# A change to a kernel

A Trainium2 kernel in Tile for eight cores. Each change is traced through the code before it is run; then its result is given, and at the end why.

## The reference

~~~python
import numpy as np
import jax
import jax.numpy as jnp
def _softmax(x, axis=-1):
    return jax.nn.softmax(x, axis=axis)
def _gelu(x):
    return jax.nn.gelu(x, approximate=True)
def _silu(x):
    return jax.nn.silu(x)
def _sigmoid(x):
    return jax.nn.sigmoid(x)
def _layernorm(x, axis=-1, eps=1e-05):
    m = jnp.mean(x, axis=axis, keepdims=True)
    v = jnp.var(x, axis=axis, keepdims=True)
    return (x - m) / jnp.sqrt(v + eps)
def _scatter_add(tgt, idx, src, axis=0):
    return tgt.at[idx].add(src)
def _segment_sum(src, seg, n):
    return jax.ops.segment_sum(src, seg, n)
kernel_name = 'mk_cond_seq_d1_seqx_r4_0f0baf'
def setup_float32(seed: int=0):
    np.random.seed(seed)
    _w = jnp.asarray
    def _rec_inputs():
        import jax
        import jax.numpy as jnp
        _rk = jax.random.key(0)
        x = -0.0003482 + 1 * jax.random.normal(jax.random.fold_in(_rk, 1), (2, 1024, 288), jnp.float32)
        _lenS = 1024 - jax.random.randint(jax.random.fold_in(_rk, 7), (2,), 0, max(1, 1024 // 4) + 1, jnp.int32)
        _lenS2 = 1024 - jax.random.randint(jax.random.fold_in(_rk, 8), (2,), 0, max(1, 1024 // 4) + 1, jnp.int32)
        cond_1152 = -0.00342701 + 1.00097 * jax.random.normal(jax.random.fold_in(_rk, 11), (2, 288), jnp.float32)
        return (x, cond_1152)
    x, cond_1152 = _rec_inputs()
    def _L0_cond_setup():
        import jax, jax.numpy as jnp
        import numpy as np
        B, T, D, H = (64, 64, 288, 16)
        HD = D // H
        EPS = 1e-06
        def _ln(x):
            mu = jnp.mean(x, axis=-1, keepdims=True)
            var = jnp.var(x, axis=-1, keepdims=True)
            return (x - mu) * jax.lax.rsqrt(var + EPS)
        def _modulate(x, shift, scale):
            return x * (1.0 + scale[:, None, :]) + shift[:, None, :]
        def _attn(x, Wq, Wk, Wv, Wp, bp):
            b, t, d = x.shape
            q = (x @ Wq).reshape(b, t, H, HD).transpose(0, 2, 1, 3)
            k = (x @ Wk).reshape(b, t, H, HD).transpose(0, 2, 1, 3)
            v = (x @ Wv).reshape(b, t, H, HD).transpose(0, 2, 1, 3)
            scores = jnp.einsum('bhqd,bhkd->bhqk', q, k) / np.sqrt(HD)
            mask = jnp.triu(jnp.ones((t, t), bool), k=1)
            scores = jnp.where(mask, -jnp.inf, scores)
            w = jax.nn.softmax(scores, axis=-1)
            ctx = jnp.einsum('bhqk,bhkd->bhqd', w, v).transpose(0, 2, 1, 3).reshape(b, t, d)
            return ctx @ Wp + bp
        def _mlp(x, W1, b1, W2, b2):
            return jax.nn.silu(x @ W1 + b1) @ W2 + b2
        key = jax.random.key(0)
        ks = jax.random.split(key, 12)
        s = lambda fan_in: 1.0 / np.sqrt(fan_in)
        return {'x': jax.random.normal(ks[0], (B, T, D), jnp.float32), 'c': jax.random.normal(ks[1], (B, D), jnp.float32), 'Wq': jax.random.normal(ks[2], (D, D), jnp.float32) * s(D), 'Wk': jax.random.normal(ks[3], (D, D), jnp.float32) * s(D), 'Wv': jax.random.normal(ks[4], (D, D), jnp.float32) * s(D), 'Wp': jax.random.normal(ks[5], (D, D), jnp.float32) * s(D), 'bp': jnp.zeros((D,), jnp.float32), 'W1': jax.random.normal(ks[6], (D, 4 * D), jnp.float32) * s(D), 'b1': jnp.zeros((4 * D,), jnp.float32), 'W2': jax.random.normal(ks[7], (4 * D, D), jnp.float32) * s(4 * D), 'b2': jnp.zeros((D,), jnp.float32), 'Wa': jax.random.normal(ks[8], (D, 6 * D), jnp.float32) * s(D), 'ba': jnp.zeros((6 * D,), jnp.float32)}
    _L0_cond_all = _L0_cond_setup()
    _L0_cond_in = {k: v for k, v in _L0_cond_all.items() if k in ('Wq', 'Wk', 'Wv', 'Wp', 'bp', 'W1', 'b1', 'W2', 'b2', 'Wa', 'ba')}
    del _L0_cond_all
    return {'x': x, 'cond_1152': cond_1152, 'L0_cond_Wq': _L0_cond_in['Wq'], 'L0_cond_Wk': _L0_cond_in['Wk'], 'L0_cond_Wv': _L0_cond_in['Wv'], 'L0_cond_Wp': _L0_cond_in['Wp'], 'L0_cond_bp': _L0_cond_in['bp'], 'L0_cond_W1': _L0_cond_in['W1'], 'L0_cond_b1': _L0_cond_in['b1'], 'L0_cond_W2': _L0_cond_in['W2'], 'L0_cond_b2': _L0_cond_in['b2'], 'L0_cond_Wa': _L0_cond_in['Wa'], 'L0_cond_ba': _L0_cond_in['ba']}
def reference_float32(x, cond_1152, L0_cond_Wq, L0_cond_Wk, L0_cond_Wv, L0_cond_Wp, L0_cond_bp, L0_cond_W1, L0_cond_b1, L0_cond_W2, L0_cond_b2, L0_cond_Wa, L0_cond_ba):
    import jax
    import jax.numpy as jnp
    def _L0_cond_ref(x, c, Wq, Wk, Wv, Wp, bp, W1, b1, W2, b2, Wa, ba):
        import jax, jax.numpy as jnp
        import numpy as np
        B, T, D, H = (64, 64, 288, 16)
        HD = D // H
        EPS = 1e-06
        def _ln(x):
            mu = jnp.mean(x, axis=-1, keepdims=True)
            var = jnp.var(x, axis=-1, keepdims=True)
            return (x - mu) * jax.lax.rsqrt(var + EPS)
        def _modulate(x, shift, scale):
            return x * (1.0 + scale[:, None, :]) + shift[:, None, :]
        def _attn(x, Wq, Wk, Wv, Wp, bp):
            b, t, d = x.shape
            q = (x @ Wq).reshape(b, t, H, HD).transpose(0, 2, 1, 3)
            k = (x @ Wk).reshape(b, t, H, HD).transpose(0, 2, 1, 3)
            v = (x @ Wv).reshape(b, t, H, HD).transpose(0, 2, 1, 3)
            scores = jnp.einsum('bhqd,bhkd->bhqk', q, k) / np.sqrt(HD)
            mask = jnp.triu(jnp.ones((t, t), bool), k=1)
            scores = jnp.where(mask, -jnp.inf, scores)
            w = jax.nn.softmax(scores, axis=-1)
            ctx = jnp.einsum('bhqk,bhkd->bhqd', w, v).transpose(0, 2, 1, 3).reshape(b, t, d)
            return ctx @ Wp + bp
        def _mlp(x, W1, b1, W2, b2):
            return jax.nn.silu(x @ W1 + b1) @ W2 + b2
        mod = jax.nn.silu(c) @ Wa + ba
        sh_msa, sc_msa, g_msa, sh_mlp, sc_mlp, g_mlp = jnp.split(mod, 6, axis=1)
        x = x + g_msa[:, None, :] * _attn(_modulate(_ln(x), sh_msa, sc_msa), Wq, Wk, Wv, Wp, bp)
        x = x + g_mlp[:, None, :] * _mlp(_modulate(_ln(x), sh_mlp, sc_mlp), W1, b1, W2, b2)
        return x
    x = _L0_cond_ref(x, cond_1152, L0_cond_Wq, L0_cond_Wk, L0_cond_Wv, L0_cond_Wp, L0_cond_bp, L0_cond_W1, L0_cond_b1, L0_cond_W2, L0_cond_b2, L0_cond_Wa, L0_cond_ba)
    return x
_drawn_inputs = setup_float32
def setup_float32(seed=0):
    import zlib
    import numpy as np
    out = dict(_drawn_inputs(seed))
    spreads = {'L0_cond_bp': (0.0, 0.1),
     'L0_cond_b1': (0.0, 0.1),
     'L0_cond_b2': (0.0, 0.1),
     'L0_cond_ba': (0.0, 0.1)}
    factors = {}
    for name, (base, spread) in spreads.items():
        noise = np.random.default_rng([zlib.crc32(name.encode()), seed]).standard_normal(out[name].shape)
        drawn = base * np.exp(spread * noise) if base else spread * noise
        out[name] = jnp.asarray(drawn.astype(out[name].dtype))
    for name, factor in factors.items():
        out[name] = (out[name] * factor).astype(out[name].dtype)
    return out
def setup_inputs():
    return {k: jnp.asarray(v).astype(jnp.bfloat16) for k, v in setup_float32(0).items()}
def reference(**inputs):
    out = reference_float32(**{k: v.astype(jnp.float32) for k, v in inputs.items()})
    return jax.tree.map(lambda v: v.astype(jnp.bfloat16), out)
~~~

## The kernel

This version passes the check below.

~~~python
from contextlib import ExitStack
import numpy as np
import ml_dtypes
import concourse.bass as bass
from concourse import mybir
from concourse.libnrt import (
    PhysicalAddress,
    get_dma_mask_from_physical,
    logical_to_physical_core_id,
)
BF = mybir.dt.bfloat16
F32 = mybir.dt.float32
ACT = mybir.ActivationFunctionType
ALU = mybir.AluOpType
POOL = mybir.EngineType.Pool
BRANCHING = [
    mybir.EngineType.PE,
    mybir.EngineType.Activation,
    mybir.EngineType.DVE,
    mybir.EngineType.Pool,
]
RL_MIN, RL_MAX = 1e-20, 1e25
T, D, H, HD, HID = 1024, 288, 16, 18, 1152
VW = HD + 1
NC3 = 3
CW = 96
EPS = 1e-6
SCALE = 1.0 / float(np.sqrt(HD))
GROUP = [list(range(8))]
def _diagonal_unit(m0, q0):
    unit = [(m0 + i, q0 + 32 * i, 32, 32 * i) for i in range(4)]
    off = 128
    for i in range(3):
        unit.append((m0 + i, q0 + 32 * i + 32, 96 - 32 * i, off))
        off += 96 - 32 * i
    return unit
UNITS = {
    "A": _diagonal_unit(0, 0),
    "B1": [(m, 128, 128, 128 * m) for m in range(4)],
    "B2": _diagonal_unit(4, 128),
}
UCOLS = {"A": 320, "B1": 512, "B2": 320}
def input_shard_spec():
    return {
        "x": ("core_a", None, None),
        "cond_1152": ("core_a", None),
    }
def _constants():
    ident = np.eye(128, dtype=np.float32)
    sel = np.zeros((128, 4), np.float32)
    for h in range(4):
        sel[32 * h + HD, h] = 1.0
    base = np.concatenate([ident, sel], axis=1).astype(ml_dtypes.bfloat16)
    p = np.arange(128)[:, None]
    c = np.arange(32)[None, :]
    masks = []
    for j in range(4):
        m = (4 * c + j >= 4 * (p % 32) + p // 32).astype(np.float32)
        masks.append(np.tile(m, (1, 4)))
    return base, np.stack(masks).astype(ml_dtypes.bfloat16)
def heads_view(w, off, n=4):
    a = w[:, off : off + 32]
    return bass.AP(a.tensor, a.offset, [a.ap[0], (HD, n), (1, 32)])
def kernel(tc, ins, outs):
    nc = tc.nc
    x = ins["x"]
    out = outs[0]
    base_np, masks_np = _constants()
    base_d = nc.inline_tensor(base_np, name="const_base")
    masks_d = nc.inline_tensor(masks_np, name="const_masks")
    W = lambda k: ins["L0_cond_" + k]
    with tc.sbuf_pool(name="sb", bufs=1) as sb, tc.sbuf_pool(
        name="wk", bufs=2
    ) as wk, tc.manual_schedule():
        front = ExitStack()
        ps_f = front.enter_context(tc.psum_pool(name="ps_f", bufs=8, reuse_waits="tile"))
        def fmisc(shape, dt, nm):
            return ps_f.tile(shape, dt, name=nm, tag="f")
        ccol = sb.tile([CW, NC3], BF, name="ccol")
        nc.scalar.dma_start(
            out=ccol[:], in_=ins["cond_1152"][0, :].rearrange("(c p) -> p c", p=CW)
        )
        base = sb.tile([128, 132], BF, name="base")
        nc.gpsimd.dma_start(out=base[:], in_=base_d[:, :])
        ident = base[:, 0:128]
        sel4 = base[:, 128:132]
        wa = sb.tile([CW + 1, NC3, 6 * D], BF, name="wa")
        wa_d = W("Wa").rearrange("(c p) n -> p c n", p=CW)
        pid = nc.sync.partition_id()
        j = pid % 4
        xin = sb.tile([128, 2, D], BF, name="xin")
        xr = x[0, :, :].rearrange("(i f) d -> i f d", f=4)
        nc.sync.dma_start(
            out=xin[:],
            in_=xr[:, bass.ds(j, 1), :].rearrange("(t p) o d -> p (t o) d", p=128),
        )
        nc.sync.dma_start(out=wa[0:CW, :, 0 : 2 * D], in_=wa_d[:, :, 0 : 2 * D])
        nc.scalar.dma_start(
            out=wa[CW : CW + 1, 2, :], in_=W("ba").rearrange("(o n) -> o n", o=1)
        )
        WPAD = NC3 * D + 16
        wqd = sb.tile([CW, WPAD], BF, name="wqd")
        wkd = sb.tile([CW, WPAD], BF, name="wkd")
        wv = sb.tile([CW, NC3, D], BF, name="wv")
        def load_qk(t, nm):
            nc.sync.dma_start(
                out=t[:, 0 : NC3 * D].rearrange("p (c n) -> p c n", c=NC3),
                in_=W(nm).rearrange("(c p) n -> p c n", p=CW),
            )
        load_qk(wkd, "Wk")
        nc.sync.dma_start(
            out=wa[0:CW, :, 3 * D : 5 * D], in_=wa_d[:, :, 3 * D : 5 * D]
        )
        nc.sync.dma_start(out=wv[:], in_=W("Wv").rearrange("(c p) n -> p c n", p=CW))
        load_qk(wqd, "Wq")
        for c0 in (2 * D, 5 * D):
            nc.sync.dma_start(out=wa[0:CW, :, c0 : c0 + D], in_=wa_d[:, :, c0 : c0 + D])
        mask = sb.tile([128, 4, 32], BF, name="mask")
        nc.sync.dma_start(
            out=mask[:].rearrange("p a b -> p (a b)"),
            in_=masks_d[bass.ds(j, 1), :, :].rearrange("o p c -> p (o c)"),
        )
        v_all = sb.tile([128, 8 * H * VW + 16], BF, name="v_all")
        nc.vector.memset(v_all[:, 8 * H * VW :], 0.0)
        zz = sb.tile([128, 512], BF, name="zz")
        nc.vector.memset(zz[:].bitcast(F32), 0.0)
        warm = sb.tile([128, 1], F32, name="warm")
        nc.vector.memset(warm[:], 0.0)
        nc.scalar.activation(warm[:], warm[:], ACT.Tanh)
        vl = sb.tile([128, 2, H, VW], BF, name="vl")
        nc.vector.memset(vl[:], 1.0)
        wp = sb.tile([128, 4, D], BF, name="wp")
        nc.vector.memset(wp[:].rearrange("p a b -> p (a b)").bitcast(F32), 0.0)
        nc.vector.memset(wkd[:, NC3 * D :], 0.0)
        nc.vector.memset(wqd[:, NC3 * D :], 0.0)
        scol = sb.tile([CW + 1, NC3], BF, name="scol")
        nc.vector.memset(scol[CW : CW + 1, :], 1.0)
        xmt = [sb.tile([CW + 1, NC3, 128], BF, name=f"xmt{q}") for q in range(2)]
        for q in range(2):
            nc.vector.memset(xmt[q][CW : CW + 1, 2, :], 1.0)
        neghalf = sb.tile([128, 2], F32, name="neghalf")
        nc.gpsimd.memset(neghalf[:], -0.5)
        wp_d = W("Wp").rearrange("(g h d) n -> h d g n", g=4, h=4, d=HD)
        for h in range(4):
            nc.sync.dma_start(out=wp[32 * h : 32 * h + HD, :, :], in_=wp_d[h])
        bpb = sb.tile([128, D], BF, name="bpb")
        b2b = sb.tile([128, D], BF, name="b2b")
        nc.sync.dma_start(
            out=bpb[:], in_=W("bp").rearrange("(o n) -> o n", o=1).broadcast_to([128, D])
        )
        nc.sync.dma_start(
            out=b2b[:], in_=W("b2").rearrange("(o n) -> o n", o=1).broadcast_to([128, D])
        )
        w2 = sb.tile([128, 9, D], BF, name="w2")
        w1 = sb.tile([CW + 1, NC3, HID], BF, name="w1")
        kt_all = sb.tile([128, 2, 2, 4, 2, 128], BF, name="kt_all")
        nc.gpsimd.memset(
            kt_all[:].rearrange("p a b c d e -> p (a b c d e)").bitcast(F32), 0.0
        )
        gath = [sb.tile([128, 2, 4, D], BF, name=f"gath{q}") for q in range(2)]
        note = sb.tile([16, 2, 8, 32], BF, name="note")
        ktl = sb.tile([128, 2, 2, 2, 128], BF, name="ktl")
        qt = sb.tile([128, 4, 256], BF, name="qt")
        ol = [sb.tile([128, D], BF, name=f"ol{q}") for q in range(2)]
        def kk(c):
            return CW + 1 if c == 2 else CW
        def ln_stats(src, n, nm):
            st = wk.tile([128, n, 6], F32, name="st" + nm)
            mv = wk.tile([128, n, 2], F32, name="mv" + nm)
            rs = wk.tile([128, n], F32, name="rs" + nm)
            for t in range(n):
                nc.vector.bn_stats(st[:, t, :], src[:, t, :])
            for t in range(n):
                nc.vector.bn_aggr(mv[:, t, :], st[:, t, :])
            nc.vector.tensor_scalar_add(rs[:], mv[:, :, 1], EPS)
            nc.gpsimd.tensor_tensor(rs[:], rs[:], neghalf[:, 0:n], ALU.pow)
            return mv, rs
        def ln_apply(src, n, dst, mv, rs):
            for t in range(n):
                nc.vector.tensor_scalar(
                    dst[:, t, :], src[:, t, :], mv[:, t, 0:1], rs[:, t : t + 1],
                    ALU.subtract, ALU.mult,
                )
        def transpose_chunk(src, n, c, alloc):
            pt = alloc([CW, n * 128], BF, f"pt{c}")
            for t in range(n):
                nc.tensor.transpose(
                    pt[:, t * 128 : (t + 1) * 128],
                    src[:, t, c * CW : (c + 1) * CW],
                    ident,
                )
            return pt
        def modulate(pt, dst, mod, c, act=True):
            sc = mod[:, 3 + c : 4 + c]
            sh = mod[:, c : c + 1]
            if c == 1 and act:
                nc.scalar.activation(
                    dst[0:CW, c, :], pt[:], ACT.Identity, bias=sh, scale=sc
                )
            else:
                nc.vector.tensor_scalar(
                    dst[0:CW, c, :], pt[:], sc, sh, ALU.mult, ALU.add
                )
        def mod_cols(dst, o0, n, nm, alloc):
            pt = alloc([CW, n], F32, nm)
            for o in range(n):
                for c in range(NC3):
                    nc.tensor.matmul(
                        pt[:, o : o + 1],
                        lhsT=wa[0 : kk(c), c, (o0 + o) * CW : (o0 + o + 1) * CW],
                        rhs=scol[0 : kk(c), c : c + 1],
                        start=(c == 0),
                        stop=(c == 2),
                    )
            return dst, pt
        def mod_evacuate(dst, pt):
            nc.vector.tensor_copy(out=dst[:, 0:3], in_=pt[:, 0:3])
            nc.vector.tensor_scalar_add(dst[:, 3:6], pt[:, 3:6], 1.0)
        def keep_warm(n, pz):
            for _ in range(n):
                nc.tensor.matmul(
                    pz[:], lhsT=zz[:, 0:128], rhs=zz[:], start=True, stop=True
                )
        for count in (3, 3, 2, 2):
            keep_warm(count, fmisc([128, 512], F32, "pz"))
        with tc.collective(
            replica_groups=GROUP,
            shared_outs=[kt_all[:], v_all[:], gath[0][:], gath[1][:], note[:]],
            sems=10,
        ) as cc:
            th0 = sb.tile([CW, NC3], F32, name="th0")
            nc.scalar.activation(th0[:], ccol[:], ACT.Tanh, scale=0.5)
            nc.vector.tensor_scalar(th0[:], th0[:], 1.0, 0.5, ALU.add, ALU.mult)
            nc.vector.tensor_mul(scol[0:CW, :], th0[:], ccol[:])
            sbc = sb.tile([CW + 1, NC3, 128], BF, name="sbc")
            nc.vector.tensor_copy(
                out=sbc[:], in_=scol[:].unsqueeze(2).to_broadcast([CW + 1, NC3, 128])
            )
            mod1 = sb.tile([CW, 6], F32, name="mod1")
            xh = sb.tile([128, 2, D], BF, name="xh")
            mv, rs = ln_stats(xin, 2, "a")
            wkp = sb.tile([CW, NC3, 4, 128], BF, name="wkp")
            wqp = sb.tile([CW, NC3, 4, 128], BF, name="wqp")
            def widen(dst, src):
                for c in range(NC3):
                    nc.vector.tensor_copy(
                        out=dst[:, c].rearrange("p g (h d) -> p (g h) d", d=32),
                        in_=heads_view(src, c * D, 16),
                    )
            widen(wkp, wkd)
            made = mod_cols(mod1, 0, 6, "pmod1", fmisc)
            ln_apply(xin, 2, xh, mv, rs)
            mod_evacuate(*made)
            keep_warm(3, fmisc([128, 512], F32, "pz"))
            xm = sb.tile([CW, NC3, 256], BF, name="xm")
            pts = [transpose_chunk(xh, 2, c, fmisc) for c in range(NC3)]
            for c in range(NC3):
                modulate(pts[c], xm, mod1, c)
            mod2 = sb.tile([CW, 6], F32, name="mod2")
            made = mod_cols(mod2, 9, 6, "pmod2", fmisc)
            def project(w, g, dst, act, alloc=fmisc):
                ps = alloc([128, 256], F32, "pp")
                if len(dst.shape) == 3:
                    ev = ps[:].rearrange("p (a b) -> p a b", a=2)
                else:
                    ev = ps[:]
                for c in range(NC3):
                    nc.tensor.matmul(
                        ps[:], lhsT=w[:, c, g], rhs=xm[:, c, :],
                        start=(c == 0), stop=(c == 2),
                    )
                if act:
                    nc.scalar.copy(out=dst, in_=ev)
                else:
                    nc.vector.tensor_copy(out=dst, in_=ev)
            for g in range(2):
                project(wkp, g, ktl[:, :, 0, g], g == 1)
            mod_evacuate(*made)
            widen(wqp, wqd)
            for t in range(2):
                pv = fmisc([128, D], F32, "pv")
                for c in range(NC3):
                    nc.tensor.matmul(
                        pv[:],
                        lhsT=xm[:, c, t * 128 : (t + 1) * 128],
                        rhs=wv[:, c, :],
                        start=(c == 0),
                        stop=(c == 2),
                    )
                dst = vl[:, t, :, 0:HD]
                srcv = pv[:].rearrange("p (h d) -> p h d", d=HD)
                if t == 0:
                    nc.vector.tensor_copy(out=dst, in_=srcv)
                else:
                    nc.scalar.copy(out=dst, in_=srcv)
            for g in range(2):
                project(wqp, g, qt[:, g], g % 2 == 1)
            for g in range(2):
                project(wkp, 2 + g, ktl[:, :, 1, g], True)
            def phys(arm, rank):
                return logical_to_physical_core_id(
                    arm.logical - arm.logical % 8 + rank, arm.node_id_4, trn_type="TRN2"
                )
            def send_peers(arm, sem, pieces):
                r = arm.logical % 8
                ranks = [(r & 4) | ((r + 1 + k) & 3) for k in range(4)]
                for rk in ranks:
                    ph = phys(arm, rk)
                    pa = PhysicalAddress.from_phys(ph, node_id=arm.node_id_4)
                    cc.remote_dma_fused(
                        [
                            bass.RemoteDMATransfer(
                                dma_engine_mask=get_dma_mask_from_physical(
                                    int(arm) % 128, ph
                                ),
                                pieces=[
                                    (
                                        [bass.Src(src)],
                                        [
                                            bass.Dst(
                                                dst, rid=pa.rid, pnc=pa.pnc,
                                                write_sem=sem.sem,
                                            )
                                        ],
                                    )
                                    for src, dst in pieces
                                ],
                            )
                        ],
                        local_sem=cc.sems[7],
                    )
            def k_pieces(me, half, gp):
                return [
                    (
                        ktl[32 * h : 32 * h + HD, half, gp].rearrange("p a b -> p (a b)"),
                        kt_all[32 * h : 32 * h + HD, half, gp, me].rearrange(
                            "p a b -> p (a b)"
                        ),
                    )
                    for h in range(4)
                ]
            def v_piece(me, m):
                return (
                    vl[32 * (m % 4) : 32 * (m % 4) + 32, m // 4].rearrange(
                        "p h d -> p (h d)"
                    ),
                    v_all[32 * me : 32 * me + 32, m * H * VW : (m + 1) * H * VW],
                )
            for arm in tc.SwitchCoreId([POOL], n=128):
                me = arm.logical % 4
                send_peers(arm, cc.sems[0], k_pieces(me, 0, 0))
                send_peers(arm, cc.sems[1], [v_piece(me, m) for m in range(4)])
                send_peers(arm, cc.sems[2], k_pieces(me, 0, 1))
                send_peers(arm, cc.sems[3], k_pieces(me, 1, 0) + k_pieces(me, 1, 1))
                send_peers(arm, cc.sems[4], [v_piece(me, m) for m in range(4, 8)])
            nc.gpsimd.dma_start(out=w2[:], in_=W("W2").rearrange("(c p) n -> p c n", p=128))
            nc.gpsimd.dma_start(out=w1[0:CW], in_=W("W1").rearrange("(c p) n -> p c n", p=CW))
            nc.gpsimd.dma_start(
                out=w1[CW : CW + 1, 2, :], in_=W("b1").rearrange("(o n) -> o n", o=1)
            )
            HALF = 4 * H * VW
            cc.wait_inc(cc.sems[0], 64, acquire=[kt_all[:, 0, 0]])
            cc.wait_inc(cc.sems[1], 64, acquire=[v_all[:, 0:HALF]])
            cc.wait_inc(cc.sems[2], 64, acquire=[kt_all[:, 0, 1]])
            cc.wait_inc(cc.sems[3], 64, acquire=[kt_all[:, 1]])
            cc.wait_inc(cc.sems[4], 64, acquire=[v_all[:, HALF:]])
            kt = sb.tile([128, 2, 2, 8, 4, 32], BF, name="kt")
            def reorder(gp, half):
                for g2 in range(2):
                    m0 = 4 * half
                    nc.vector.tensor_copy(
                        out=kt[:, gp, g2, m0 : m0 + 4].rearrange("p m j i -> p j m i"),
                        in_=kt_all[:, half, gp, :, g2].rearrange(
                            "p j (m i) -> p j m i", m=4
                        ),
                    )
            reorder(0, 0)
            front.close()
            attn = ExitStack()
            ps_s = attn.enter_context(
                tc.psum_pool(name="ps_s", bufs=3, reuse_waits="tile")
            )
            ps_c = attn.enter_context(
                tc.psum_pool(name="ps_c", bufs=1, reuse_waits="tile")
            )
            ps_m = attn.enter_context(
                tc.psum_pool(name="ps_m", bufs=1, reuse_waits="tile")
            )
            def misc(shape, dt, nm):
                return ps_m.tile(shape, dt, name=nm, tag="misc")
            def big(shape, dt, nm):
                return ps_s.tile(shape, dt, name=nm, tag="s")
            wps = sb.tile([128, 4, D], BF, name="wps")
            xb = sb.tile([128, 2, D], F32, name="xb")
            b2g = sb.tile([128, D], F32, name="b2g")
            w2s = sb.tile([128, 9, D], BF, name="w2s")
            gh = sb.tile([128, D], BF, name="gh")
            def gate(col, nm):
                pg = misc([128, D], F32, nm)
                for c in range(NC3):
                    nc.tensor.matmul(
                        pg[:],
                        lhsT=sbc[0 : kk(c), c, :],
                        rhs=wa[0 : kk(c), c, col : col + D],
                        start=(c == 0),
                        stop=(c == 2),
                    )
                return pg
            def gated_weights():
                p1 = gate(2 * D, "g_msa")
                yield
                g1 = sb.tile([128, D], BF, name="g1")
                nc.vector.tensor_copy(out=g1[:], in_=p1[:])
                bg = sb.tile([128, D], F32, name="bg")
                nc.gpsimd.tensor_mul(bg[:], g1[:], bpb[:])
                nc.gpsimd.tensor_add(
                    xb[:], xin[:], bg[:].unsqueeze(1).to_broadcast([128, 2, D])
                )
                cc.wait_inc(
                    cc.sems[7], 20 * 16, acquire_for_writing=[ktl[:], vl[:]],
                    block_collective=True,
                )
                nc.gpsimd.tensor_mul(
                    wps[:], wp[:], g1[:].unsqueeze(1).to_broadcast([128, 4, D])
                )
                yield
                p2 = gate(5 * D, "g_mlp")
                yield
                g2 = sb.tile([128, D], BF, name="g2")
                nc.vector.tensor_copy(out=g2[:], in_=p2[:])
                nc.gpsimd.tensor_scalar_mul(gh[:], g2[:], 0.5)
                nc.gpsimd.tensor_mul(b2g[:], g2[:], b2b[:])
                yield
            def scores(kind, g):
                s = [big([128, 2, 512], F32, f"s{i}") for i in range(2)]
                for m, q0, n, off in UNITS[kind]:
                    for h4 in range(4):
                        r0 = 32 * h4
                        nc.tensor.matmul(
                            s[h4 // 2][:, h4 % 2, off : off + n],
                            lhsT=kt[r0 : r0 + HD, g // 2, g % 2, m].rearrange(
                                "p j i -> p (j i)"
                            ),
                            rhs=qt[r0 : r0 + HD, g, q0 : q0 + n],
                            start=True,
                            stop=True,
                        )
                return s
            def expo(kind, s, p):
                ncol = UCOLS[kind]
                nc.scalar.activation(p[:, :, 0:ncol], s[:, :, 0:ncol], ACT.Exp, scale=SCALE)
            def causal(kind, p):
                if kind != "B1":
                    v = p[:, :, 0:128]
                    m_ = mask[:].rearrange("p a b -> p (a b)").unsqueeze(1)
                    nc.vector.tensor_mul(v, v, m_.to_broadcast([128, 4, 128]))
            def context(kind, g, p, ctx):
                for i, (m, q0, n, off) in enumerate(UNITS[kind]):
                    for h4 in range(4):
                        h = 4 * g + h4
                        c0 = g * 128 + q0 % 128
                        nc.tensor.matmul(
                            ctx[32 * h4 : 32 * h4 + 32, c0 : c0 + n],
                            lhsT=v_all[:, (m * H + h) * VW : (m * H + h) * VW + 32],
                            rhs=p[:, h4, off : off + n],
                            start=(i == 0 and kind != "B2"),
                            stop=False,
                            skip_group_check=True,
                            tile_position=(0, 32 * h4),
                        )
            def add_zeros(g, count, ctx):
                for _ in range(count):
                    nc.tensor.matmul(
                        ctx[0:32, g * 128 : g * 128 + 128],
                        lhsT=zz[:, 0:32],
                        rhs=zz[:, 0:128],
                        start=False,
                        stop=False,
                        skip_group_check=True,
                        tile_position=(0, 0),
                    )
            o_again = sb.tile([128, D], BF, name="o_again")
            ok = sb.tile([128, 32], BF, name="ok")
            flag = sb.tile([1, 1], mybir.dt.int32, name="flag")
            total = sb.tile([1, 1], F32, name="total")
            ones = sb.tile([128, 1], BF, name="ones")
            nc.gpsimd.memset(ones[:], 1.0)
            rl_all = sb.tile([128, 32], F32, name="rl_all")
            low = sb.tile([128, 32], BF, name="low")
            high = sb.tile([128, 32], BF, name="high")
            def check_sums():
                nc.gpsimd.tensor_scalar(low[:], rl_all[:], RL_MIN, None, ALU.is_ge)
                nc.gpsimd.tensor_scalar(high[:], rl_all[:], RL_MAX, None, ALU.is_le)
                nc.gpsimd.tensor_mul(ok[:], low[:], high[:])
            def normalize(parts, cn, ctx, alloc, first):
                gs = sum(parts, [])
                n = len(gs)
                cs = wk.tile([128, n, 128], BF, name="cs")
                for part in parts:
                    i, k = part[0] - gs[0], len(part)
                    nc.vector.tensor_copy(
                        out=cs[:, i : i + k].rearrange("p g q -> p (g q)"),
                        in_=ctx[:, part[0] * 128 : (part[0] + k) * 128],
                    )
                    yield
                pl = alloc([128, 4 * n], F32, "pl")
                for i in range(n):
                    nc.tensor.matmul(
                        pl[:, 4 * i : 4 * i + 4], lhsT=cs[:, i], rhs=sel4,
                        start=True, stop=True,
                    )
                yield
                rl = rl_all[:, first : first + 4 * n]
                nc.vector.reciprocal(rl, pl[:])
                rb = wk.tile([128, n, 4, 32], BF, name="rb")
                nc.vector.tensor_copy(
                    out=rb[:].rearrange("p n h r -> p (n h) r"),
                    in_=rl.unsqueeze(2).to_broadcast([128, 4 * n, 32]),
                )
                yield
                pb = alloc([128, n, 128], F32, "pb")
                for i in range(n):
                    nc.tensor.matmul(
                        pb[:, i], lhsT=rb[:, i].rearrange("p a b -> p (a b)"), rhs=ident,
                        start=True, stop=True,
                    )
                yield
                nc.vector.tensor_mul(cn[:, gs[0] : gs[0] + n, :], cs[:], pb[:])
                yield
            def tail_tiles(q):
                t = lambda nm, shape, dt: sb.tile(shape, dt, name=f"{nm}_{q}")
                return dict(
                    x1=t("x1", [128, 1, D], F32),
                    x2=t("x2", [128, 1, D], BF),
                    x1b=t("x1b", [128, D], F32),
                    u=t("u", [128, 9, 128], BF),
                    tt=[t(f"tt{k}", [128, 384], F32) for k in range(3)],
                )
            tiles_of = [tail_tiles(q) for q in range(2)]
            def tail(qb, cn, banks, again=False):
                po = banks("po", [128, D], F32)
                for g in range(3):
                    nc.tensor.matmul(
                        po[:], lhsT=cn[:, g, :], rhs=wps[:, g, :],
                        start=(g == 0), stop=False,
                    )
                if qb == 1:
                    yield
                nc.tensor.matmul(
                    po[:], lhsT=cn[:, 3, :], rhs=wps[:, 3, :], start=False, stop=True
                )
                yield
                x1, x2, x1b, u, tts = (
                    tiles_of[qb][nm] for nm in ("x1", "x2", "x1b", "u", "tt")
                )
                nc.vector.tensor_add(x1[:, 0, :], po[:], xb[:, qb, :])
                mv, rs = ln_stats(x1, 1, "m")
                nc.gpsimd.tensor_add(x1b[:], x1[:, 0, :], b2g[:])
                if qb == 0 and not again:
                    for c3 in range(3):
                        nc.gpsimd.tensor_mul(
                            w2s[:, 3 * c3 : 3 * c3 + 3],
                            w2[:, 3 * c3 : 3 * c3 + 3],
                            gh[:].unsqueeze(1).to_broadcast([128, 3, D]),
                        )
                yield
                ln_apply(x1, 1, x2, mv, rs)
                yield
                xm = xmt[qb]
                pts = banks("pt", [CW, NC3, 128], BF)
                for c in range(NC3):
                    transpose_chunk(x2, 1, c, lambda s_, d_, n_: pts[c])
                yield
                for c in range(NC3):
                    modulate(pts[c], xm, mod2, c, act=(qb == 1))
                yield
                def hidden(k):
                    ph = banks(f"ph{k}", [128, 384], F32)
                    for c in range(NC3):
                        for c3 in range(3):
                            c9 = 3 * k + c3
                            nc.tensor.matmul(
                                ph[:, c3 * 128 : (c3 + 1) * 128],
                                lhsT=w1[0 : kk(c), c, c9 * 128 : (c9 + 1) * 128],
                                rhs=xm[0 : kk(c), c, :],
                                start=(c == 0 and c3 == 0),
                                stop=(c == 2),
                                skip_group_check=True,
                            )
                    tt = tts[k]
                    nc.scalar.activation(tt[:], ph[:], ACT.Tanh, scale=0.5)
                    return ph, tt
                def gated(k, ph, tt):
                    nc.vector.scalar_tensor_tensor(
                        u[:, 3 * k : 3 * k + 3, :].rearrange("p a b -> p (a b)"),
                        tt[:],
                        1.0,
                        ph[:],
                        ALU.add,
                        ALU.mult,
                    )
                def project_down(c9s):
                    for c9 in c9s:
                        nc.tensor.matmul(
                            pw[:], lhsT=u[:, c9, :], rhs=w2s[:, c9, :],
                            start=(c9 == 0), stop=(c9 == 8),
                        )
                h0 = hidden(0)
                yield
                h1 = hidden(1)
                yield
                gated(0, *h0)
                yield
                if qb == 0:
                    gated(1, *h1)
                    yield
                h2 = hidden(2)
                if qb == 1:
                    gated(1, *h1)
                yield
                gated(2, *h2)
                yield
                pw = banks("pw", [128, D], F32)
                project_down(range(6))
                yield
                project_down(range(6, 9))
                yield
                if again:
                    nc.vector.tensor_add(o_again[:], pw[:], x1b[:])
                    nc.gpsimd.tensor_copy(out=ol[qb][:], in_=o_again[:])
                else:
                    nc.vector.tensor_add(ol[qb][:], pw[:], x1b[:])
                yield
            def recv(qb, b):
                return cc.sems[5 + qb if b == 0 else 8 + qb]
            def to_rank0(arm, dst, src, sem):
                ph = phys(arm, 0)
                pa = PhysicalAddress.from_phys(ph, node_id=arm.node_id_4)
                cc.remote_dma(
                    dst,
                    src,
                    remote_sem=sem,
                    pid=pa.pnc,
                    routing_id=pa.rid,
                    dma_engine_mask=get_dma_mask_from_physical(int(arm) % 128, ph),
                )
            def send_block(arm, qb):
                r = arm.logical % 8
                to_rank0(arm, gath[qb][:, r // 4, r % 4, :], ol[qb][:], recv(qb, r // 4))
            def announce(arm, qb):
                r = arm.logical % 8
                to_rank0(arm, note[:, qb, r], zz[0:16, 0:32], recv(1, r // 4))
            def store_block(qb):
                dst = out.rearrange("b (q p j) d -> q p b j d", q=2, p=128, j=4)[qb]
                for b in range(2):
                    nc.sync.dma_start(
                        out=dst[:, b].rearrange("p j d -> p (j d)"),
                        in_=gath[qb][:, b].rearrange("p j d -> p (j d)"),
                    )
            work = [("A", g) for g in range(4)]
            for g in range(4):
                work += [("B1", g), ("B2", g)]
            PAD = [0, 4, 8, 4, 0, 8, 8, 8, 8, 3, 0, 0]
            n = len(work)
            cn = [sb.tile([128, 4, 128], BF, name=f"cn{q}") for q in range(2)]
            def shared(nm, shape, dt):
                if nm == "ph1":
                    return big([128, 2, 512], dt, nm)[:, 0, 0:384]
                if nm == "pw":
                    return ps_c.tile(shape, dt, name=nm, tag="ctx")
                t = misc(shape, dt, nm)
                return [t[:, c] for c in range(NC3)] if nm == "pt" else t
            def idle(count, ps):
                for _ in range(count):
                    nc.tensor.matmul(
                        ps, lhsT=zz[:, 0:128], rhs=zz[:, 0:256], start=True, stop=True
                    )
            def begin(k):
                kind, g = work[k]
                p = wk.tile([128, 4, 512], BF, name="p", bufs=3)
                s = scores(kind, g)
                for i in range(2):
                    expo(kind, s[i], p[:, 2 * i : 2 * i + 2])
                return p
            ctx = [ps_c.tile([128, 512], F32, name="ctx_a", tag="ctx"), None]
            p_of = {0: begin(0)}
            project(wqp, 2, qt[:, 2], False, misc)
            gates_done = gated_weights()
            def mask_probs(k):
                causal(work[k][0], p_of[k])
            def attend(k):
                kind, g = work[k]
                qb = 0 if kind == "A" else 1
                if k == 4:
                    ctx[1] = ps_c.tile([128, 512], F32, name="ctx_b", tag="ctx")
                context(kind, g, p_of.pop(k), ctx[qb])
                add_zeros(g, PAD[k], ctx[qb])
            def advance(gen):
                try:
                    next(gen)
                    return True
                except StopIteration:
                    return False
            norm0 = normalize([[0, 1], [2, 3]], cn[0], ctx[0], misc, 0)
            tail0 = tail(0, cn[0], shared)
            on_pe = {5: norm0, 6: norm0, 7: tail0, 9: tail0}
            on_dve = {2: norm0, 4: norm0, 5: norm0, 6: norm0, 7: tail0, 8: tail0, 9: tail0}
            for k in range(n):
                if k + 1 < n:
                    p_of[k + 1] = begin(k + 1)
                if k > 0:
                    attend(k - 1)
                if k in on_pe:
                    next(on_pe[k])
                if k == 5:
                    add_zeros(0, 8, ctx[1])
                if k == 0:
                    reorder(1, 0)
                mask_probs(k)
                if k == 3:
                    reorder(0, 1)
                if k == 4:
                    reorder(1, 1)
                if k in on_dve:
                    next(on_dve[k])
                if k == 0:
                    project(wqp, 3, qt[:, 3], False, misc)
                    for _ in range(1):
                        nc.tensor.matmul(
                            ctx[0][:], lhsT=zz[:, 0:128], rhs=zz[:], start=True, stop=True
                        )
                if k in (1, 4):
                    advance(gates_done)
                    advance(gates_done)
            next(tail0)
            next(tail0)
            norm_b = normalize([[0, 1, 2]], cn[1], ctx[1], big, 16)
            norm_c = normalize([[3]], cn[1], ctx[1], big, 28)
            next(norm_b)
            next(tail0)
            attend(n - 1)
            next(norm_c)
            next(norm_b)
            next(norm_c)
            idle(4, ctx[1][:, 0:256])
            next(norm_b)
            next(norm_c)
            next(norm_b)
            next(norm_c)
            idle(3, ctx[1][:, 0:256])
            bank = [big([128, 2, 512], F32, f"last{i}") for i in range(3)]
            last_banks = {
                "po": bank[0][:, 0, 0:D],
                "pt": [
                    t_[0:CW, 0:64].bitcast(BF)
                    for t_ in (bank[0][:, 1], bank[1][:, 0], bank[2][:, 0])
                ],
                "pw": bank[1][:, 1, 0:D],
                "ph1": bank[0][:, 1, 0:384],
                "ph2": bank[2][:, 1, 0:384],
            }
            def last_bank(nm, shape, dt):
                return last_banks[nm] if nm in last_banks else misc(shape, dt, nm)
            allowed = sb.tile([128, 4, 128], BF, name="allowed")
            negative = sb.tile([128, 512], F32, name="negative")
            sm = sb.tile([128, 1024], F32, name="sm")
            top = sb.tile([128, 1], F32, name="top")
            pe = sb.tile([128, 1024], BF, name="pe")
            pet = sb.tile([128, 8, 128], BF, name="pet")
            rsum = sb.tile([128, 1], F32, name="rsum")
            o_all = sb.tile([128, 4, 4, 32], BF, name="o_all")
            def attention_again():
                nc.vector.memset(allowed[:], 0.0)
                nc.vector.memset(o_all[:], 0.0)
                for m in range(4):
                    nc.vector.tensor_copy(
                        out=allowed[:, m, 32 * m : 32 * m + 32], in_=mask[:, 0, :]
                    )
                    if m < 3:
                        nc.vector.memset(allowed[:, m, 32 * m + 32 :], 1.0)
                flip = bank[0][:, 0].bitcast(BF)[:, 0:512]
                for m in range(4):
                    nc.tensor.transpose(
                        flip[:, 128 * m : 128 * m + 128], allowed[:, m], ident
                    )
                nc.vector.tensor_scalar(
                    negative[:], flip, 1.0, 1e30, ALU.subtract, ALU.mult
                )
                for qb in range(2):
                    keys = 4 * (qb + 1)
                    for h in range(H):
                        g, h4 = h // 4, h % 4
                        r0 = 32 * h4
                        for half in range(qb + 1):
                            ps = bank[half][:, 0]
                            nc.tensor.matmul(
                                ps,
                                lhsT=qt[r0 : r0 + HD, g, 128 * qb : 128 * qb + 128],
                                rhs=kt[
                                    r0 : r0 + HD, g // 2, g % 2, 4 * half : 4 * half + 4
                                ].rearrange("p m j i -> p (m j i)"),
                                start=True,
                                stop=True,
                            )
                            dst = sm[:, 512 * half : 512 * half + 512]
                            if half == qb:
                                nc.vector.tensor_add(dst, ps, negative[:])
                            else:
                                nc.vector.tensor_copy(out=dst, in_=ps)
                        nc.vector.reduce_max(
                            top[:], sm[:, 0 : 128 * keys], axis=mybir.AxisListType.X
                        )
                        nc.vector.tensor_scalar_mul(top[:], top[:], -SCALE)
                        nc.scalar.activation(
                            pe[:, 0 : 128 * keys], sm[:, 0 : 128 * keys], ACT.Exp,
                            bias=top[:, 0:1], scale=SCALE,
                        )
                        pt = bank[2][:, 0].bitcast(BF)
                        for m in range(keys):
                            nc.tensor.transpose(
                                pt[:, 128 * m : 128 * m + 128],
                                pe[:, 128 * m : 128 * m + 128],
                                ident,
                            )
                        nc.vector.tensor_copy(
                            out=pet[:, 0:keys].rearrange("p m q -> p (m q)"),
                            in_=pt[:, 0 : 128 * keys],
                        )
                        pc = bank[1][:, 1, 0:VW]
                        for m in range(keys):
                            c0 = (m * H + h) * VW
                            nc.tensor.matmul(
                                pc, lhsT=pet[:, m], rhs=v_all[:, c0 : c0 + VW],
                                start=(m == 0), stop=(m == keys - 1),
                            )
                        nc.vector.reciprocal(rsum[:], pc[:, HD : HD + 1])
                        nc.vector.tensor_scalar_mul(
                            o_all[:, g, h4, 0:HD], pc[:, 0:HD], rsum[:, 0:1]
                        )
                    for g in range(4):
                        flip = bank[0][:, 1].bitcast(BF)[:, 0:128]
                        nc.tensor.transpose(
                            flip, o_all[:, g].rearrange("p h d -> p (h d)"), ident
                        )
                        nc.vector.tensor_copy(out=cn[qb][:, g], in_=flip)
                    redo_banks = dict(last_banks)
                    redo_banks["ph0"] = bank[2][:, 0, 0:384]
                    redo = tail(qb, cn[qb], lambda nm, shape, dt: redo_banks[nm], True)
                    while advance(redo):
                        pass
            last = tail(1, cn[1], last_bank)
            next(norm_b)
            next(last)
            next(norm_c)
            check_sums()
            next(last)
            next(tail0)
            next(tail0)
            count = bank[2][0:1, 0, 0:32]
            nc.tensor.matmul(count, lhsT=ones[:], rhs=ok[:], start=True, stop=True)
            next(last)
            nc.vector.reduce_sum(total[:], count, axis=mybir.AxisListType.X)
            next(tail0)
            nc.vector.tensor_scalar(flag[:], total[:], 128.0 * 32 - 0.5, None, ALU.is_gt)
            next(tail0)
            next(last)
            next(tail0)
            next(last)
            next(last)
            next(tail0)
            why = "a flag of 0 or 1 made above"
            plain_pool = nc.values_load(
                flag[0:1, 0:1], engines=[POOL], skip_runtime_bounds_check_because=why
            )
            for arm in tc.SwitchCoreId([POOL], n=128):
                with tc.If(plain_pool != 0):
                    announce(arm, 0)
                    send_block(arm, 0)
            while advance(last):
                pass
            plain = nc.values_load(
                flag[0:1, 0:1], engines=BRANCHING, skip_runtime_bounds_check_because=why
            )
            with tc.If(plain == 0):
                attention_again()
            for arm in tc.SwitchCoreId([POOL], n=128):
                with tc.If(plain_pool == 0):
                    announce(arm, 0)
                    send_block(arm, 0)
                announce(arm, 1)
                send_block(arm, 1)
                if arm.logical % 8 == 0:
                    cc.wait_inc(recv(0, 0), 4 * 16, acquire=[gath[0][:, 0]])
                    cc.wait_inc(recv(0, 1), 4 * 8, acquire=[gath[0][:, 1]])
                    cc.wait_inc(
                        recv(1, 0), 3 * 4 * 16, acquire=[gath[1][:, 0], note[:, :, 0:4]]
                    )
                    cc.wait_inc(
                        recv(1, 1), 3 * 4 * 8, acquire=[gath[1][:, 1], note[:, :, 4:8]]
                    )
            with tc.If(pid == 0):
                for qb in range(2):
                    store_block(qb)
            attn.close()
~~~

## The check

Each version is built for the chip and then run in the instruction-level simulator with its race detector on. The run must end, and the outputs must be finite and agree with the reference within bounds. A version can fail by a data race, a semaphore race, a deadlock, NaN or inf, wrong values, a read of memory that it has not written, or a refusal by the build. The simulator fills memory that was never written with NaN and refuses most reads of bytes that still belong to an earlier tile. Tile gives a tile its slot at its first write; tiles of one tag take their slots in the order in which the code first writes them, while other ready work may be reordered; a deadlock over slots is found when the kernel is built.

## Change 1, to the kernel above

~~~diff
--- before.py
+++ after.py
@@ -469,16 +469,20 @@
                             tile_position=(0, 32 * h4),
                         )
             def add_zeros(g, count, ctx):
-                for _ in range(count):
+                done = 0
+                while done < count:
+                    n = 4 if count - done >= 4 else 1
+                    c0 = 0 if n == 4 else g * 128
                     nc.tensor.matmul(
-                        ctx[0:32, g * 128 : g * 128 + 128],
+                        ctx[0:32, c0 : c0 + 128 * n],
                         lhsT=zz[:, 0:32],
-                        rhs=zz[:, 0:128],
+                        rhs=zz[:, 0 : 128 * n],
                         start=False,
                         stop=False,
                         skip_group_check=True,
                         tile_position=(0, 0),
                     )
+                    done += n
             o_again = sb.tile([128, D], BF, name="o_again")
             ok = sb.tile([128, 32], BF, name="ok")
             flag = sb.tile([1, 1], mybir.dt.int32, name="flag")
@@ -660,7 +664,7 @@
             work = [("A", g) for g in range(4)]
             for g in range(4):
                 work += [("B1", g), ("B2", g)]
-            PAD = [0, 4, 8, 4, 0, 8, 8, 8, 8, 3, 0, 0]
+            PAD = [0, 4, 8, 8, 0, 8, 8, 8, 8, 3, 0, 0]
             n = len(work)
             cn = [sb.tile([128, 4, 128], BF, name=f"cn{q}") for q in range(2)]
             def shared(nm, shape, dt):
@@ -693,6 +697,9 @@
                 qb = 0 if kind == "A" else 1
                 if k == 4:
                     ctx[1] = ps_c.tile([128, 512], F32, name="ctx_b", tag="ctx")
+                    nc.tensor.matmul(
+                        ctx[1][:], lhsT=zz[:, 0:128], rhs=zz[:], start=True, stop=True
+                    )
                 context(kind, g, p_of.pop(k), ctx[qb])
                 add_zeros(g, PAD[k], ctx[qb])
             def advance(gen):
~~~

### Trace

1. The diff, hunk by hunk.
- `add_zeros`: the loop of `count` matmuls of 128 columns at `g * 128` becomes a loop that issues 512-column matmuls over columns 0 to 511 while four or more remain, then 128-column ones at `g * 128`. It touches `ctx` (one 2 KiB bank, partitions 0-31) and reads `zz`.
- `PAD[3]` goes from 4 to 8.
- `attend`: at `k == 4`, after `ctx[1]` is created, one matmul of zeros with `start=True` over `ctx[1][:]`, 128 partitions by 512 columns. It touches the `ctx` tag of `ps_c` (bufs=1).

2. Trips of the new loop. count=0: no trip. count=4: one trip, n=4, c0=0, done=4. count=8: two trips. count=3: 3-0<4, so n=1, c0=g*128, three trips. The loop always ends. The direct call `add_zeros(0, 8, ctx[1])` gives two wide trips.

3. Operand legality. `ctx[0:32, 0:512]` is 512 fp32, exactly one bank, the limit the Trainium skill's PSUM page gives for a matmul output. `lhsT=zz[:, 0:32]` is K=128, M=32; `rhs=zz[:, 0:512]` is the full width of `zz` `[128, 512]`. Output start partition 0 matches `tile_position=(0, 0)`. `zz` is cleared wholly by `nc.vector.memset(zz[:].bitcast(F32), 0.0)`, so 0 times 0 adds finite zeros.

4. What do the wide adds hit in `ctx[0]`? They add zero with `start=False` over all four groups' columns, some of which `context` may not have written yet. In loop k=0: `begin(1)`, no attend, then the `k == 0` branch issues a `start=True` zero matmul over `ctx[0][:]`, all 128 partitions and 512 columns. So data is zero and every bit set before `attend(0)` at loop k=1. PAD[0]=0, so the first wide add is `attend(1)` in loop k=2. No unwritten read follows for `ctx[0]`.

5. Does a later `start=True` in the same bank destroy earlier data? `context` uses `start=(i == 0 and kind != "B2")`, so for kind A, each group's first matmul has start. The PSUM page says `first_mm` clears bits of the whole bank on the written quadrants, not data. Take `attend(0)`: for h4=0, i=0: partitions 0-31, columns `c0 = 0*128 + q0 % 128 = 0`, n=32. Unit A is (0,0,32,0),(1,32,32,32),(2,64,32,64),(3,96,32,96),(0,32,96,128),(1,64,64,224),(2,96,32,288).
i=0 clears the bank's bits in the quadrant and sets columns 0-31. i=1 to 3 find bits clear and overwrite columns 32-127; i=4 to 6 accumulate. The pass through group 0 is right.

6. Group 1 in `attend(1)`: i=0 with start clears all bits of the quadrant, including group 0's columns. Group 0's sums are already complete, so its data stays. Then i=1 to 3 overwrite, i=4 to 6 accumulate. Now the add: previously `add_zeros(1, 4)` wrote columns 128-255, whose bits were set. Now it writes 0-511: group 0 columns 0-127 have bits **clear** in quadrant 0, because group 1's start cleared them. A matmul without start onto a clear bit overwrites. So zero replaces group 0's finished context in partitions 0-31.

7. Test that against the order. Could anything set group 0's bits again between? In loop k=2 `begin(3)` writes the `s` banks, `attend(1)` issues 28 context matmuls into columns 128-255 and then the wide add. No write to `ctx[0]` columns 0-127 comes between the group 1 start and the add. Engine order on the PE is program order per the TensorE page, so the add follows the start. The Trainium skill's PSUM page states the mechanism: a second group's `first_mm` clears the first group's bits and the next write without `first_mm` "overwrites its partial sum instead of adding", with no error.

8. Was group 0 already evacuated? `norm0 = normalize([[0, 1], [2, 3]], ...)` copies `ctx[:, 0:256]` at its first `next`. `on_dve` holds norm0 at k=2, 4, 5, 6. At loop k=2 the order is `attend(1)` first (with the wide add), then `next(on_dve[2])`, the copy of groups 0 and 1. So group 0 is read after being zeroed in partitions 0-31: head 0 of group 0, rows 0-17 and the row-sum at row `HD`=18 are zero for block 0.

9. Consequence. `pl` comes from `cs` and `sel4`, with `sel[32*h + HD, h] = 1`: for group 0, h=0 the sum is 0. `nc.vector.reciprocal(rl, pl[:])` gives inf for those 128 queries. `rb` copies inf, and the matmul `pb` with `rhs=ident` multiplies inf by zeros of the identity: inf × 0 is NaN. `pb[:, 0]` therefore contains NaN over broad columns, including the other heads' rows only as far as lhsT rows mix: output [m, q] = sum over p of rb[p, m]·ident[p, q], with m = 32h+r; m in head 0 gets inf·0 = NaN.

10. Does the fallback mask this? `check_sums` tests `rl_all` against `RL_MAX = 1e25`; inf fails, so `flag` is 0 and `attention_again` would recompute both blocks from `qt`, `kt` and `v_all`. It rewrites `cn[0]`, `cn[1]` and reruns `tail`, storing `ol`. That design might make final outputs finite. But the check counts NaN or inf "on the way" too; the first inf appears at `reciprocal` in `rl_all`, a finite-to-infinite step long before the branch.

11. The B side, to finish. `ctx[1]` is created at k==4 and the new zero matmul clears it with `start=True`; then B1 group 0 starts with i=0. PAD[4]=0. `attend(5)` is B2 group 0 with no start, then two wide adds over 0-511. Bits: B1 g0 i=0 start cleared all columns, then set 0-127. Columns 128-511 are clear and overwritten with zero: harmless, they hold zero. Bits get set there. `attend(6)` is B1 g1 with start i=0: clears bits of columns 0-127 in quadrant 0; PAD[6]=8 then zeroes group 0 of block 1 as well. `norm_b` copies much later, so the same loss occurs there.
The extra loop call `add_zeros(0, 8, ctx[1])` at k=5 follows `attend(4)`; columns 0-127 have bits set, so it is harmless.

12. Slots and order. `ctx_b` takes the `ctx` slot after `ctx_a`'s last reader, norm0's second copy at k=4 under `on_dve`; its first write moves from `context` to the new zero matmul, both in `attend(4)` in loop k=5, after that copy. No cycle arises. `PAD[3]=8` only adds a second wide trip.

13. Weighing. Step 6 is certain on every schedule, since PE order fixes it: head 0 of groups 0 (and later 1 and 2) in block 0 becomes zero before evacuation, the reciprocal is inf, and `pb` NaN. The fallback could repair the outputs, which leaves some chance of passing if inf on the way is tolerated; otherwise the non-finite value is the first fault met, ahead of any wrong value. The forecast is NaN or inf.

Verdict before the run: it produces NaN or inf (chance of passing: 7 in 100).

### Result

The version produced NaN or inf.

~~~text
concourse.bass_interp.WorkerFailure: Worker process crashed during simulation: 1 (exit code 1), 2 (exit code 1), 3 (exit code 1), 4 (exit code 1), 6 (exit code 1)
Worker 1 raised bass_rust.NonfiniteError: rl_all_2904 has 8192 nonfinite elements, 12.5%
(The other workers' errors are in this exception's `raised`, and on stderr.)
~~~

## Trying a fix

Steps 6 to 9. The `rb` copy reads `rl_all` as 128×16×32 = 65536 elements; 8192, or 12.5%, are two of sixteen columns: head 0 of groups 0 and 2. Both banks are zeroed with bits set beforehand, so `context` must stop clearing them, covering both blocks.

~~~diff
--- before.py
+++ after.py
@@ -464,5 +464,5 @@
                             lhsT=v_all[:, (m * H + h) * VW : (m * H + h) * VW + 32],
                             rhs=p[:, h4, off : off + n],
-                            start=(i == 0 and kind != "B2"),
+                            start=False,
                             stop=False,
                             skip_group_check=True,
~~~

The zero matmul at `k == 0` and the new one in `attend` put zeros and set bits over each whole bank before `context` runs. Every later write then accumulates, so a wide add contributes exact zero to finished groups. The risks are a group check on accumulation after `stop=True`, which `skip_group_check=True` should cover, and a later fault hidden so far. Waits and slots are unchanged, which weighs strongly for a pass. Chance of passing: 93 in 100.

The patched version passed the check.

The run confirms that the patched version passes; it was not run on a chip. The patch cures the fault: no `context` matmul clears bits, and 512-column adds, `PAD[3]` and the zero matmul all stay. It gives up each group's own overwrite, so sums rest on both zero matmuls. The column choice in `add_zeros` was another place to mend. "Every later write then accumulates" is false: `idle` later writes `ctx[1]` with `start=True`, after the copies.

## Why change 1 failed

The deciding rule is the Trainium skill's, on its PSUM page: a matmul with `first_mm` clears the written-bits of the whole bank on its quadrants, and one without it overwrites where the bit is clear. Before the change each add wrote only its own group's columns, whose bits were set.

On a chip only the checker objects, by the printed code: sums lost there too fail `RL_MAX`, and `attention_again` recomputes both blocks before sending (not run).

The trace in hindsight. The forecast was right, and by the real cause. Step 6 decided it, with step 8 fixing the copy's place.

Step 13 is false in "head 0 of groups 0 (and later 1 and 2) in block 0": the groups are 0 and 2, since group 1 is copied in loop k=2 and zeroed only in loop k=3.

Step 11 is false for `attend(5)` in "Columns 128-511 are clear": `add_zeros(0, 8, ctx[1])` in loop k=5 had already set those bits. It also omits that `attend(8)` zeroes group 1 of block 1. The block 1 loss is real by the code and was not reached by the failing run; the patched version cannot have it, since `context` clears no bits there.

Step 10's doubt is settled: here the inf on the way fails the check, where the `rb` copy reads `rl_all`.

To carry over. When a zero-adding matmul without `start` is widened over a PSUM bank, check for every column it newly covers, in the quadrants it writes, whether a later group's `start` has cleared that column's written-bit and the widened matmul then writes it before its data is copied out.
